# A change to a kernel

A Trainium2 kernel in raw Bass. Each change is traced through the code before it is run; then its result is given, and at the end why.

## The inputs

From the reference program:

~~~python
kernel_name = 'mk_gnn_preln_d2_gnn_r8_f19c20'
~~~

The reference program's inputs, by name, type and shape:

~~~text
x: float32 [6250, 128]
src: int32 [206250]
dst: int32 [206250]
edge_attr_64: float32 [206250, 64]
L0_gnn_W1: float32 [128, 128]
L0_gnn_b1: float32 [128]
L0_gnn_W2: float32 [128, 128]
L0_gnn_b2: float32 [128]
L1_gnn_u: float32 [64, 64]
L1_gnn_w1: float32 [256, 256]
L1_gnn_b1: float32 [256]
L1_gnn_w2: float32 [256, 256]
L1_gnn_b2: float32 [256]
L1_gnn_w3: float32 [256, 128]
L1_gnn_b3: float32 [128]
~~~

## The kernel

This version passes the check below. Parts that the changes do not touch are left out, as marked.

~~~python
import itertools
from contextlib import ExitStack
import concourse.bass as bass
from concourse import mybir
ALU = mybir.AluOpType
ACT = mybir.ActivationFunctionType
AX = mybir.AxisListType
F32 = mybir.dt.float32
F16 = mybir.dt.float16
I32 = mybir.dt.int32
I16 = mybir.dt.int16
P = 128
# ... lines 13 to 15 left out
NP = HI * P
# ... lines 17 to 34 left out
FETCHES = 2 * NB
AC = 10
AE = P * AC
# ... lines 38 to 44 stand in the diff
AK = 512 // AH
TURNS = AT // (AQ * AU)
UNITS_A = AU * TURNS
BW = 4
RB = 4
CR = 3
# ... lines 51 to 57 stand in the diff
PADC = 2
EP = E + P * PADC
SB = 7
SR = 160
RA = AE // SR
RT = 2 * RA
NSR = RT * AH
SKIP = -(-OVER // SR)
LEAD = SKIP * SR - OVER
FAR = 1e6
ABOVE = 30000.0
CLIP = 1000
SC1 = 4096.0
TOP = 16384.0
EPS = 1e-5
# ... lines 73 to 79 stand in the diff
            return ctx.enter_context(nc.sbuf_tensor(name, shape, dt))
        def ps(name, shape, ctx):
            return ctx.enter_context(nc.psum_tensor(name, shape, F32))
        def sem(name, ctx=top):
            return ctx.enter_context(nc.semaphore(name))
# ... lines 85 to 91 left out
        ident = sb("ident", [P, P], F32)
# ... lines 93 to 95 left out
        rounds_i = sb("rounds_i", [1, 2], I32)
# ... lines 97 to 103 left out
        agg = sb("agg", [2 * EF, NP + AW], F32)
        b1_sb = sb("b1_sb", [P, 1], F32)
        class Chain:
            def __init__(self, eng, s):
                self.eng, self.s, self.n = eng, s, 0
            def step(self, ins):
                self.n += 1
                ins.then_inc(self.s, 1)
            def wait(self):
                self.eng.wait_ge(self.s, self.n)
            def link(self, ins):
                self.step(ins)
                self.wait()
            def reuse(self, k, depth):
                if k >= depth:
                    self.eng.wait_ge(self.s, self.n - depth + 1)
# ... lines 120 to 127 left out
        def gate(eng, s, value):
            eng.wait_ge(s, value)
            eng.sem_inc(s_gate, 1)
        def inverse_root(ch, y, root, d, t):
            ch.link(nc.vector.reciprocal(y, root))
            ch.link(nc.vector.tensor_tensor(t, y, y, ALU.mult))
            ch.link(nc.vector.tensor_tensor(t, t, d, ALU.mult))
            ch.link(nc.vector.tensor_scalar(t, t, -0.5, 1.5, ALU.mult, ALU.add))
            ch.link(nc.vector.tensor_tensor(y, y, t, ALU.mult))
        def fetch_codes(pool, start, start_i, ql, indices, fetched, r, i, h):
            nc.gpsimd.tensor_copy(start_i[:, h, :], start[:, bass.ds(i * 4 + 2 * h, 2)]).then_inc(indices, 1)
            gate(pool, indices, r * NB + i * 2 + (h + 1))
            for k in range(2):
                nc.gpsimd.indirect_dma_start(
                    out=ql[:, h, k, :, :].rearrange("p s t -> p (s t)"), out_offset=None, in_=ql_d,
                    in_offset=bass.IndirectOffsetOnAxis(ap=start_i[:, h, k:k + 1], axis=0)).then_inc(fetched[h], 16)
        def subtract_codes(pool, ql, fetched, relative, r, i, h):
            gate(pool, fetched[h], r * (NB // 2 * 32) + i * 32 + 32)
            nc.gpsimd.tensor_tensor(
                ql[:, h, :, :, 0], ql[:, h, :, :, 0],
                pcode[:, bass.ds(i * 4 + 2 * h, 2)].unsqueeze(2).to_broadcast([TP, 2, P]), ALU.subtract
            ).then_inc(relative, 1)
            gate(pool, relative, (r * NB + i * 2 + h) * 2 + 1)
            nc.gpsimd.tensor_scalar(ql[:, h, :, :, 0], ql[:, h, :, :, 0], float(CLIP), None, ALU.min
                                    ).then_inc(relative, 1)
        held = {}
        def hold_rounds(eng, name, s_most):
            eng.wait_ge(s_most, 1)
            held[name] = eng.value_load(rounds_i[0:1, 0:1], min_val=1, max_val=ROUNDS)
# ... lines 157 to 161 left out
        with ExitStack() as pre:
            adst = sb("adst", [AH, 2, AE], I32, pre)
            heads = sb("heads", [AH, RT], F32, pre)
            spread = sb("spread", [AH, RT, AH], F32, pre)
# ... lines 166 to 176 left out
        with ExitStack() as ph:
# ... lines 178 to 200 left out
            rnd = sb("rnd", [1, 1], F32, ph)
            cap = sb("cap", [1, AROUNDS], F32, ph)
# ... lines 203 to 209 left out
            ones = sb("ones", [AH, P], F32, ph)
# ... lines 211 to 216 left out
            arows = sb("arows", [P, AU, AQ, AC, EF], F32, ph)
            hot = sb("ahot", [P, AS, HOT], F32, ph)
            arel = hot[0:AH, :, :].rearrange("q s n -> q (s n)")[:, 0:2 * AE].rearrange("q (t e) -> q t e", t=2)
            relT = sb("relT", [P, AT, AC], F32, ph)
            iota_w = sb("iota_w", [P, AW], F32, ph)
# ... lines 222 to 227 stand in the diff
            next_p = small_p[:, 0, 0:HI]
            mx_p = small_p[0:1, 0, 64:64 + HI]
            rank_p = ps("rank_p", [P, 512], ph)
            norm_p = rank_p[:, 0:1]
            fac_p = rank_p[0:HI, P:3 * P].rearrange("q (t p) -> q t p", p=P)
            HEADS = ((0, tp[:, 0, :]), (512, tp[:, 1, :]), (1024, rank_p[:, P:P + NSR - 1024]))
# ... lines 234 to 239 stand in the diff
            s_fac_d = sem("s_fac_d", ph)
            s_edges = sem("s_edges", ph)
            s_iota = sem("s_iota", ph)
# ... lines 243 to 257 left out
            s_small_p = sem("s_small_p", ph)
# ... lines 259 to 267 left out
            s_dve = sem("s_dve", ph)
            s_pad = sem("s_pad1", ph)
            s_x = sem("s_x1", ph)
            s_shift = sem("s_shift", ph)
            s_w = sem("s_w1", ph)
# ... lines 273 to 278 stand in the diff
            s_loaded = [sem(f"s_loaded{k}", ph) for k in range(AU)]
            s_hot = sem("s_hot", ph)
            s_summed = sem("s_summed", ph)
            s_turn = sem("s_turn", ph)
            s_moved = sem("s_moved", ph)
# ... lines 284 to 293 left out
            s_node = sem("s_node", ph)
            s_loops = sem("s_loops", ph)
            s_most = sem("s_most", ph)
# ... lines 297 to 303 stand in the diff
                with nc.allow_non_contiguous_dma(reason="one element of each row or tile, once"):
                    sp.dma_start(adst[0:AH - 1, 1, :], dst[AE - OVER:E - AE].rearrange("(q e) -> q e", e=2 * AE)[:, 0:AE]
                                 ).then_inc(s_adst, 16)
                    sp.dma_start(adst[1:AH, 0, :], dst[2 * AE - OVER:E].rearrange("(q e) -> q e", e=2 * AE)[:, 0:AE]
                                 ).then_inc(s_adst, 16)
                    sp.dma_start(adst[0:1, 0, :], dst[0:AE].rearrange("(q e) -> q e", q=1)).then_inc(s_adst, 16)
                    sp.dma_start(adst[AH - 1:AH, 1, :], dst[E - AE:E].rearrange("(q e) -> q e", q=1)).then_inc(s_adst, 16)
# ... lines 311 to 317 stand in the diff
                        with nc.allow_non_contiguous_dma(reason="the last edges, one per partition"):
                            sp.dma_start(to[0:ET, EC:EC + 1], of[P * EC:E].rearrange("(p c) -> p c", c=1)
                                         ).then_inc(s_edges, 16)
                def load_unit(r, i, k):
                    n = i * AU + k if r is None else (r * TURNS + i) * AU + k
                    if k == 0 and r is None:
                        at = max(i * (AU * AQ * AE) - OVER, 0)
                    elif k == 0:
                        at = sp.value_load(at_i[0:1, bass.ds(i, 1)], min_val=0, max_val=E - AE)
# ... lines 327 to 335 stand in the diff
                        for b in range(4):
                            load_nodes_part(b * 12, b * 12 + 12)
                        sp.wait_ge(s_pad, 1)
                        sp.dma_start(h[0:TAIL, HI - 1, :], x[(HI - 1) * P:N, :]).then_inc(s_x, 16)
                    elif n == AU + 2:
                        load_edges()
                    elif n == AU + 10:
                        rounds = attr_rounds(sp)
                sp.wait_ge(s_const, 4)
                with sp.If(rounds > 1):
                    with sp.Fori(1, rounds) as r:
                        with sp.Fori(0, TURNS) as i:
                            for k in range(AU):
# ... lines 349 to 355 left out
            def _(pool):
                nc.gpsimd.iota(rel[:, :], [[1, P]], base=0, channel_multiplier=-1,
                               allow_small_or_imprecise_dtypes=True).then_inc(s_iota, 1)
                nc.gpsimd.memset(ones[:, :], 1.0).then_inc(s_iota, 1)
                nc.gpsimd.iota(tgt[:, :], [[P, HI]], base=0, channel_multiplier=1,
                               allow_small_or_imprecise_dtypes=True).then_inc(s_targets, 1)
                nc.gpsimd.iota(at_i[:, :], [[AU * AQ * AE, TURNS]], base=-OVER, channel_multiplier=0,
# ... lines 363 to 369 stand in the diff
                nc.gpsimd.memset(agg[:, :], 0.0).then_inc(s_const, 1)
                nc.gpsimd.memset(cnt[:, HI:HI + 1], float(E)).then_inc(s_targets, 1)
                nc.gpsimd.memset(half[:, :], float(SR * NSR // 2 + LEAD - SR)).then_inc(s_targets, 1)
                nc.gpsimd.memset(qlpad[:, 0:PADC * 2:2], FAR).then_inc(s_pads, 1)
                nc.gpsimd.memset(qlpad[:, 1:PADC * 2:2], 0.0).then_inc(s_pads, 1)
                nc.gpsimd.iota(iota_mv[:, :], [[1, HI], [HI, PN]], base=0, channel_multiplier=0,
                               allow_small_or_imprecise_dtypes=True)
                nc.gpsimd.iota(iota_lo[:, :], [[1, P]], base=0, channel_multiplier=0,
                               allow_small_or_imprecise_dtypes=True)
                nc.gpsimd.iota(pcode[:, :], [[MV * TP, FETCHES]], base=0, channel_multiplier=MV,
                               allow_small_or_imprecise_dtypes=True)
                nc.gpsimd.iota(node_i[:, :, :], [[PN * TP, FETCHES], [1, PN]], base=0, channel_multiplier=PN,
# ... lines 382 to 387 stand in the diff
                    if k % SB == 0 and k >= RB * SB:
                        pool.wait_ge(s_recounted, k - (RB - 1) * SB)
                    nc.gpsimd.indirect_dma_start(
                        out=rows[:, k % (RB * SB), :], out_offset=None, in_=dst.rearrange("(r c) -> r c", c=1),
                        in_offset=bass.IndirectOffsetOnAxis(ap=row_i[:, k:k + 1], axis=0)).then_inc(s_rows[k // SB], 16)
                pool.wait_ge(s_bound, 3)
                nc.gpsimd.partition_all_reduce(bound[:, :], bound[:, :], P, bass.bass_isa.ReduceOp.max
                                               ).then_inc(s_bound, 1)
                pool.wait_ge(s_bound, 4)
                nc.gpsimd.tensor_scalar(inv2[:, :], bound[:, :], 1.0 / TOP, 1e-30, ALU.mult, ALU.max
# ... lines 398 to 411 left out
                    subtract_codes(pool, ql_1, fetched1, relative1, 0, 0, h)
                hold_rounds(pool, "pool", s_most)
# ... lines 414 to 427 stand in the diff
                        base_i[0:1, bass.ds(i * AU + k, 1), 0:AQ].rearrange("a u q -> a (u q)"),
                        engines=[mybir.EngineType.DVE], min_val=0, max_val=NP)
                    dve.wait_ge(s_summed, n + (AU + 1))
# ... lines 431 to 437 stand in the diff
                    nc.vector.tensor_tensor(g_lo[:, k:k + n, :], scaled[:, q % 2, 0:n, :], g_hi[:, k:k + n, :],
                                            ALU.subtract).then_inc(s_lo, 1)
                nc.vector.memset(h[:, HI - 1, :], 0.0).then_inc(s_pad, 1)
                dve.sem_inc(s_moved, AS * AQ)
                dve.wait_ge(s_iota, 1)
                nc.vector.tensor_scalar(below[:, :], rel[:, :], -1.0, None, ALU.is_equal)
                nc.vector.tensor_scalar(corner[:, :], rel[:, :], float(P - 1), None, ALU.is_equal)
                nc.vector.tensor_scalar(ident[:, :], rel[:, :], 0.0, None, ALU.is_equal).then_inc(s_iota, 1)
                ch.step(nc.vector.memset(inv[:, :], 1.0 / SC1))
# ... lines 447 to 454 stand in the diff
                ch_h.link(nc.vector.tensor_copy(heads[0:1, SKIP:RA], adst[0:1, 0, LEAD:AE - OVER:SR]))
# ... lines 456 to 461 stand in the diff
                dve.wait_ge(s_const, 4)
# ... lines 463 to 479 stand in the diff
                        continue
                    if 24 <= m < 24 + len(SPLIT):
# ... lines 482 to 484 left out
                    if m < HI // SB:
                        for k in range(m * SB, (m + 1) * SB):
                            ch.step(nc.vector.bn_stats(stats[:, k, :], h[:, k, :]))
                    elif m == 7:
                        ch.wait()
                        for k in range(HI):
                            ch.step(nc.vector.bn_aggr(mean_var[:, k, :], stats[:, k, :]))
                        ch.wait()
                        nc.vector.tensor_scalar(var[:, :], mean_var[:, :, 1], EPS, None, ALU.add).then_inc(s_var, 1)
                    elif m == 16:
                        dve.wait_ge(s_root, 1)
                        inverse_root(ch, rstd[:, :], root[:, :], var[:, :], tmp[:, :])
                        nc.vector.scalar_tensor_tensor(out=shift[:, :], in0=mean_var[:, :, 0], scalar=-1.0,
                                                       in1=rstd[:, :], op0=ALU.mult, op1=ALU.mult).then_inc(s_shift, 1)
                    elif m == 9:
                        dve.wait_ge(s_node, 2)
                        ch.step(nc.vector.tensor_scalar(hi_n[:, :, :], node_i[:, :, :], P.bit_length() - 1, None,
                                                        ALU.logical_shift_right))
                        ch.link(nc.vector.tensor_scalar(node_i[:, :, :], node_i[:, :, :], P - 1, None, ALU.bitwise_and))
                        nc.vector.tensor_copy(loops[:, :, :, 1], node_i[:, :, :]).then_inc(s_loops, 1)
                        nc.vector.tensor_tensor(loops[:, :, :, 0], turn_n[:, :, :], hi_n[:, :, :], ALU.add
                                                ).then_inc(s_loops, 1)
                    elif m == 8:
                        dve.wait_ge(s_w, 32)
                        nc.vector.tensor_tensor(square[:, :], W1_sb[:, :], W1_sb[:, :], ALU.mult).then_inc(s_square, 1)
                        nc.vector.memset(ones_p[:, :], 1.0).then_inc(s_square, 1)
                    elif m == 10:
                        dve.wait_ge(s_edges, 64)
                        for n, c in EDGES:
                            ch.step(nc.vector.tensor_scalar(hi_i[0:n, c], src_i[0:n, c], 7, None, ALU.logical_shift_right))
                        ch.wait()
                        for n, c in EDGES:
                            ch.step(nc.vector.tensor_scalar(src_i[0:n, c], src_i[0:n, c], P - 1, None, ALU.bitwise_and))
                        ch.wait()
                    elif m == 11:
                        for n, c in EDGES:
                            ch.step(nc.vector.tensor_copy(ql[0:n, c, 1], src_i[0:n, c]))
                            nc.vector.scalar_tensor_tensor(out=ql[0:n, c, 0], in0=dst_i[0:n, c], scalar=float(HI),
                                                           in1=hi_i[0:n, c], op0=ALU.mult, op1=ALU.add
                                                           ).then_inc(s_codes, 1)
                        ch.wait()
                    elif m == 19:
                        dve.wait_ge(s_recounted, HI)
                        ch.link(nc.vector.tensor_scalar(cnt2[:, :], sign2[:, :], 0.5, SR / 2.0, ALU.mult, ALU.add))
                        nc.vector.tensor_tensor(cnt[:, 0:HI], cnt[:, 0:HI], cnt2[:, :], ALU.add).then_inc(s_first, 1)
                    elif m == 21:
                        dve.wait_ge(s_small_p, 4)
                        nc.vector.tensor_copy(next_sb[:, :], next_p[:, :]).then_inc(s_next, 1)
                        dve.wait_ge(s_next, 1)
                        ch.link(nc.vector.tensor_tensor(deg[:, :], next_sb[:, :], cnt[:, 0:HI], ALU.subtract))
                        nc.vector.tensor_scalar(deg[:, :], deg[:, :], 1.0, 1.0, ALU.add, ALU.max).then_inc(s_var, 1)
                    elif m == 22:
                        dve.wait_ge(s_var, 2)
                        dve.wait_ge(s_root, 2)
                        inverse_root(ch, dis[:, :], droot[:, :], deg[:, :], dtmp[:, :])
                        dve.sem_inc(s_dis, 1)
                        ch.link(nc.vector.tensor_scalar(sdis[:, :], dis[:, :], SC1, None, ALU.mult))
                        nc.vector.tensor_tensor(slope[:, :], rstd[:, :], sdis[:, :], ALU.mult).then_inc(s_sdis, 1)
                        nc.vector.tensor_tensor(offset[:, :], shift[:, :], sdis[:, :], ALU.mult).then_inc(s_sdis, 1)
                    elif m == 23:
                        dve.wait_ge(s_small_p, 6)
                        nc.vector.tensor_copy(firstT[:, :], firstT_p[:, :]).then_inc(s_firstT, 1)
                        dve.wait_ge(s_firstT, 1)
                        ch.link(nc.vector.tensor_tensor(pairT[:, :], nextT_p[:, PN - 1:P:PN], firstT[:, 0:P:PN],
                                                        ALU.subtract))
                        nc.vector.tensor_reduce(mxT[:, :], pairT[:, :], AX.X, ALU.max).then_inc(s_mxT, 1)
                    elif m == 25:
                        dve.wait_ge(s_small_p, 7)
                        nc.vector.tensor_copy(disT[:, :], disT_p[:, :]).then_inc(s_disT, 1)
                    elif m == 26:
                        dve.wait_ge(s_small_p, 8)
                        ch.link(nc.vector.tensor_reduce(mx[:, 0:1], mx_p[:, :], AX.X, ALU.max))
                        ch.link(nc.vector.tensor_scalar(mx[:, 0:1], mx[:, 0:1], float(P - 1 + PN), None, ALU.add))
                        ch.link(nc.vector.tensor_copy(most_i[:, :], mx[:, 0:1]))
                        nc.vector.tensor_scalar(rounds_i[:, 0:1], most_i[:, :], P.bit_length() - 1, None,
                                                ALU.logical_shift_right).then_inc(s_most, 1)
                    elif m == 28:
                        dve.wait_ge(s_small_p, 9)
                        nc.vector.tensor_copy(pstart[:, :], start_p[:, :]).then_inc(s_pstart, 1)
                    elif m == 17:
                        dve.wait_ge(s_norm, 1)
                        ch_b = Chain(dve, s_bound)
                        ch_b.link(nc.vector.tensor_scalar(bound[:, :], b1_sb[:, :], -1.0, None, ALU.mult))
                        ch_b.link(nc.vector.tensor_tensor(bound[:, :], bound[:, :], b1_sb[:, :], ALU.max))
                        ch_b.link(nc.vector.scalar_tensor_tensor(out=bound[:, :], in0=norm[:, :], scalar=float(F) ** 0.5,
                                                                 in1=bound[:, :], op0=ALU.mult, op1=ALU.add))
                    elif m == 30:
                        dve.wait_ge(s_inv2, 1)
                        nc.vector.reciprocal(scale2[:, :], inv2[:, :])
                    elif m == 36:
# ... lines 575 to 591 stand in the diff
            def _(act):
                def count_rows(b):
                    for k in range(b * SB, (b + 1) * SB):
# ... lines 595 to 615 left out
                for f, (t, c, n) in enumerate(AFILL):
                    act.wait_ge(s_aturned, f + 1)
                    nc.scalar.copy(relT[:, t:AT:2, c:c + n].rearrange("p q c -> p c q"),
                                   tp[:, f % 2, 0:n * AH].rearrange("p (c q) -> p c q", q=AH)
                                   ).then_inc(s_akept, 1)
# ... lines 621 to 624 left out
                act.wait_ge(s_small_p, 2)
                for t in range(2):
                    for k in range(AQ):
                        n, q = divmod(2 * k + t, AQ)
                        nc.scalar.copy(base_i[:, n::2, q], base_p[:, t * AH + k:(t + 1) * AH:AQ]).then_inc(s_base, 1)
# ... lines 630 to 669 left out
                for q in range(len(SPLIT)):
                    scale(q)
                hold_rounds(act, "act", s_most)
# ... lines 673 to 701 stand in the diff
                pe.wait_ge(s_heads_f, 4)
                pe.wait_ge(s_akept, len(AFILL))
                for a, to in HEADS:
                    n = min(512, NSR - a)
# ... lines 706 to 712 stand in the diff
                        pe.wait_ge(s_heads_b, len(HEADS))
                        nc.tensor.matmul(norm_p[:, :], square[:, :], ones_p[:, :], start=True, stop=True
                                         ).then_inc(s_norm_p, 1)
                    elif m == 10:
                        rounds = attr_rounds(pe)
                    elif m == 18:
                        pe.wait_ge(s_shift, 1)
                        pe.wait_ge(s_norm, 1)
                        for k, of in enumerate((rstd, shift)):
                            nc.tensor.transpose(fac_p[:, k, :], of[:, :], ident[:, :]).then_inc(s_fac_p, 1)
                    elif m == 20:
                        pe.wait_ge(s_first, 1)
                        nc.tensor.matmul(next_p[:, :], below[:, :], cnt[:, 0:HI], start=True, stop=False)
                        nc.tensor.matmul(next_p[:, :], corner[:, :], cnt[:, 1:HI + 1], start=False, stop=True
                                         ).then_inc(s_small_p, 2)
                        nc.tensor.transpose(firstT_p[:, :], cnt[:, 0:HI], ident[:, :]).then_inc(s_small_p, 1)
                    elif m == 22:
                        pe.wait_ge(s_next, 1)
                        nc.tensor.transpose(nextT_p[:, :], next_sb[:, :], ident[:, :]).then_inc(s_small_p, 1)
                    elif m == 24:
                        pe.wait_ge(s_dis, 1)
                        pe.wait_ge(s_mxT, 1)
                        nc.tensor.transpose(disT_p[:, :], dis[:, :], ident[:, :]).then_inc(s_small_p, 1)
                        nc.tensor.transpose(mx_p[:, :], mxT[:, :], ident[0:HI, 0:HI]).then_inc(s_small_p, 1)
                    elif m == 27:
                        pe.wait_ge(s_startT, 16)
                        pe.wait_ge(s_disT, 1)
                        nc.tensor.transpose(start_p[:, :], startT[:, 0:TP * PN:PN], ident[0:FETCHES, 0:FETCHES]
                                            ).then_inc(s_small_p, 1)
                hold_rounds(pe, "pe", s_most)
                with pe.If(rounds > 1):
# ... lines 744 to 750 stand in the diff
        TURN = [NB - 2, NB - 1] + list(range(NB - 2))
        DONE = [BN * b // P for b in range(NB + 1)]
        UNITS = BG * GU
        WINDOWS = BG * GW
        M1, M2 = w1.shape[1] // P, w2.shape[1] // P
        assert M1 == M2 and DONE[NB] == HI
        KU = F + EF
# ... lines 758 to 770 left out
        with ExitStack() as first:
            code = sb("code", [P, 2, 2, BP, 2], F16, first)
            st = sb("st", [P, 2, GU, UP, P], F16, first)
# ... lines 774 to 785 left out
        assert cuts[-1] <= GU * UP * MV
# ... lines 787 to 789 left out
        w1u, dis_g = w1u[0:EF, :], dis_g[0:NB * 4, :]
# ... lines 791 to 795 left out
        u_sb = sb("u_sb", [EF, 1], F32)
# ... lines 797 to 805 left out
        with ExitStack() as ph:
# ... lines 807 to 873 left out
            def next_stage(eng, n):
                eng.drain()
                eng.sem_inc(s_stage, 1)
                eng.wait_ge(s_stage, 5 * n)
            class Rounds:
# ... lines 879 to 894 left out
                def gpsimd(self, pool, rounds):
                    def fetch(r, i, h):
                        gate(pool, self.turned, r * NB + i * 2 + (h + 1))
                        fetch_codes(pool, start_1, start_i1, ql_1, self.indices, self.fetched, r, i, h)
                    def subtract(r, i, h):
                        subtract_codes(pool, ql_1, self.fetched, self.relative, r, i, h)
                    def next_round(r):
                        nc.gpsimd.tensor_scalar(start_1[:, :], start_1[:, :], float(P), float(E), ALU.add, ALU.min
                                                ).then_inc(self.s_start, 1)
                        gate(pool, self.s_start, r + 2)
                    if self.layer == 1:
                        with pool.Fori(0, rounds) as r:
                            with pool.Fori(0, NB // 2 - 1) as i:
                                for h in range(2):
                                    fetch(r, i + 1, h)
                                    subtract(r, i + 1, h)
                            next_round(r)
                            for h in range(2):
                                fetch(r + 1, 0, h)
                                subtract(r + 1, 0, h)
                    else:
                        nc.gpsimd.tensor_copy(start_1[:, :], pstart[:, :]).then_inc(self.s_start, 1)
                        gate(pool, self.s_start, 1)
                        with pool.Fori(0, rounds) as r:
                            fetch(r, 0, 0)
                            with pool.Fori(0, NB // 2 - 1) as i:
                                fetch(r, i, 1)
                                subtract(r, i, 0)
                                fetch(r, i + 1, 0)
                                subtract(r, i, 1)
# ... lines 925 to 963 left out
                def scalar(self, act, rounds):
                    def take_codes(r, b):
                        gate(act, self.turned, r * NB + b + 3)
                        gate(act, self.hot_ready, (r * NB + b) * (BG * GU) + 1)
                        nc.scalar.copy(
                            code[:, bass.ds(b % 2, 1), :, :, :].rearrange("p a t w d -> p (a t w) d"),
                            code_p[:, :, :, :].rearrange("p t k w -> p (t k w)").unsqueeze(2)
                            .to_broadcast([P, 2 * BP, 2])).then_inc(self.codes_ready, 1)
# ... lines 972 to 1045 left out
            general = [Rounds(1), Rounds(2)]
            block = ph.enter_context(nc.Block(no_gpsimd_drain=True))
            @block.sync
            def _(sp):
                def load_weights():
                    sp.dma_start(W_sb[:, :], W2).then_inc(s_w, 16)
                    sp.dma_start(w1a[:, :], w1[0:F, :]).then_inc(s_w, 16)
                    for t in range(2):
                        sp.dma_start(w1b[t * EF:(t + 1) * EF, :], w1[F:KU, :]).then_inc(s_w, 16)
                    sp.dma_start(w1u[:, :], w1[KU:KU + EF, :]).then_inc(s_w, 16)
# ... lines 1056 to 1092 left out
                sp.dma_start(b1_row[:, :], b1.rearrange("(a n) -> a n", a=1).to_broadcast([P, F])).then_inc(s_row, 16)
# ... lines 1094 to 1119 left out
            def _(pool):
                def add_half(e):
# ... lines 1122 to 1130 left out
                    nc.gpsimd.tensor_scalar(out=h0[:, h, :, :], in0=h0[:, h, :, :], scalar1=0.0, scalar2=0.5,
                                            op0=ALU.max, op1=ALU.mult).then_inc(h_halved, 1)
# ... lines 1133 to 1200 left out
            def _(dve):
                def vectors():
                    nc.vector.tensor_scalar(scale_own[:, :], dis[:, :], inv[:, 0:1], None, ALU.mult).then_inc(s_ident, 1)
                    nc.vector.tensor_scalar(scale_next[:, :], dis[:, :], scale2[:, 0:1], None, ALU.mult
                                            ).then_inc(s_ident, 1)
                def small_vectors():
                    dve.wait_ge(s_small, 1)
                    dve.wait_ge(s_w, 16 * W_LOADS)
                    nc.vector.tensor_tensor(c1_sb[:, :], c1_sb[:, :], lin_p[:, 0, 0:M1], ALU.add).then_inc(s_c1, 1)
                    nc.vector.tensor_scalar(scale_out[0:GP, :], lin_p[0:GP, 1, 0:NB * 4], inv2[0:GP, 0:1], 0.5,
                                            ALU.mult, ALU.mult).then_inc(s_c1, 1)
                    nc.vector.tensor_scalar(b2_row[:, :], b2_row[:, :], 0.5, None, ALU.mult).then_inc(s_c1, 1)
# ... lines 1213 to 1225 left out
                def low(t):
                    c, n = DONE[t], DONE[t + 1] - DONE[t]
                    dve.wait_ge(hi_ready, t + 1)
                    nc.vector.tensor_tensor(g2[:, c:c + n, 1, :], uv[:, t % 2, 0:n, :], g2[:, c:c + n, 0, :],
                                            ALU.subtract).then_inc(lo_ready, 1)
                def join(e):
                    b, h = TURN[e], e % 2
                    dve.wait_ge(across_ready[h], 32 * (e // 2 + 1))
                    nc.vector.tensor_tensor(agg[:, b * BN:(b + 1) * BN], agg[:, b * BN:(b + 1) * BN],
                                            across[:, h, :], ALU.add).then_inc(joined, 1)
# ... lines 1236 to 1251 left out
                def finish(e):
                    b, h = TURN[e], e % 2
                    step = [0]
                    def link(ins):
                        step[0] += 1
                        ins.then_inc(s_chain, 1)
                        dve.wait_ge(s_chain, e * CHAIN + step[0])
# ... lines 1259 to 1262 left out
                    for k in range(GN4):
                        ins = nc.vector.scalar_tensor_tensor(
                            out=hl[0:GP, k, :], in0=lin_p[0:GP, k, :], scalar=scale_out[0:GP, b * 4 + k:b * 4 + k + 1],
                            in1=b2_row[0:GP, :], op0=ALU.mult, op1=ALU.add).then_inc(t_ready, 1)
# ... lines 1267 to 1273 left out
                    dve.wait_ge(s_chain, e * CHAIN + step[0])
# ... lines 1275 to 1277 left out
                    dve.wait_ge(s_chain, e * CHAIN + step[0])
# ... lines 1279 to 1301 left out
                    dve.sem_inc(s_chain, CHAIN - step[0])
# ... lines 1303 to 1306 left out
                nc.vector.tensor_copy(ident16[:, :], ident[:, :]).then_inc(s_ident, 1)
# ... lines 1308 to 1357 left out
            def _(act):
                def take_codes(b):
# ... lines 1360 to 1362 left out
                    nc.scalar.copy(
                        code[:, b % 2, :, :, :].rearrange("p t w d -> p (t w) d"),
                        code_p[:, :, :, :].rearrange("p t k w -> p (t k w)").unsqueeze(2)
                        .to_broadcast([P, 2 * BP, 2])).then_inc(codes_ready, 1)
# ... lines 1367 to 1712 left out
~~~

## The check

Each version is built for the chip and then run in the instruction-level simulator with its race detector on. The run must end, and the outputs must be finite and agree with the reference within bounds. A version can fail by a data race, a semaphore race, a deadlock, NaN or inf, wrong values, a read of memory that it has not written, or a refusal by the build. The simulator fills memory that was never written with NaN and refuses most reads of bytes that still belong to an earlier tile.

## Change 1, to the kernel above

~~~diff
--- before.py
+++ after.py
@@ -38,7 +38,10 @@
 AT = -(-E // AE)
 OVER = AT * AE - E
 AH = AT // 2
-AW = 44
+AB = AC // 2
+AV = 29
+AO = 15
+AW = AO + AV
 AQ = 3
 AU = 6
 AS = 3
@@ -51,7 +54,8 @@
 GB = 5
 SPLIT = [(k, min(GB, HI - k)) for k in range(0, HI, GB)]
 EF = 64
-HOT = AQ * AC * AW + EF - AW
+HOT = AQ * AC * EF
+QS = 128
 EC = E // P
 ET = E - P * EC
 EDGES = ((P, slice(0, EC)), (ET, slice(EC, EC + 1)))
@@ -73,7 +77,7 @@
 ROUNDS = -(-E // P) + 1
 AROUNDS = -(-NP // AW)
 assert RA * SR == AE and SKIP < RA and 0 < LEAD < SR and 1024 < NSR <= 1408 and NP < ABOVE
-assert OVER % AC == 0 and 0 < OVER < AE and TURNS * AQ * AU == AT and AU % AS == 0
+assert OVER % AB == 0 and P * AB < OVER < AE and 2 * AB == AC and TURNS * AQ * AU == AT and AU % AS == 0
 def build(nc, x, src, dst, attr, W1, b1, W2, b2, u, w1, c1, w2, c2, w3, c3, out):
     with ExitStack() as top:
         def sb(name, shape, dt, ctx=top):
@@ -222,6 +226,8 @@
             base_i = sb("base_i", [1, UNITS_A, BW], I32, ph)
             at_i = sb("at_i", [1, TURNS], I32, ph)
             base_q = sb("base_q", [AH, 2], F32, ph)
+            reach_q = sb("reach_q", [AH, 2], F32, ph)
+            reach = sb("reach", [1, 1], F32, ph)
             tp = ps("tp1", [P, 2, 512], ph)
             agg_p = ps("agg_p", [P, AS, 512], ph)
             small_p = ps("small_p", [P, 2, 512], ph)
@@ -234,6 +240,7 @@
             last_p = small_p[0:1, 0, 256:256 + AT]
             firstT_p, nextT_p, disT_p = (small_p[0:HI, 1, k * P:(k + 1) * P] for k in range(3))
             base_p = small_p[0:1, 1, 0:AT]
+            reach_p = small_p[0:1, 0, 0:AT]
             start_p = small_p[0:TP, 1, 3 * P:3 * P + FETCHES]
             s_fac_p = sem("s_fac_p", ph)
             s_facT = sem("s_facT", ph)
@@ -273,6 +280,8 @@
             s_adst = sem("s_adst", ph)
             s_base = sem("s_base", ph)
             s_arel = sem("s_arel", ph)
+            s_reach = sem("s_reach", ph)
+            s_zero = sem("s_zero", ph)
             s_aturned = sem("s_aturned", ph)
             s_akept = sem("s_akept", ph)
             s_rounds = sem("s_rounds", ph)
@@ -297,7 +306,7 @@
             AFILL = [(t, c, min(AK, AC - c)) for t in range(2) for c in range(0, AC, AK)]
             def attr_rounds(eng):
                 eng.wait_ge(s_rounds, 1)
-                return eng.value_load(rounds_i[0:1, 1:2], min_val=1, max_val=AROUNDS)
+                return eng.value_load(rounds_i[0:1, 1:2], min_val=1, max_val=AROUNDS + 1)
             block = ph.enter_context(nc.Block(no_gpsimd_drain=True))
             @block.sync
             def _(sp):
@@ -311,7 +320,7 @@
                 def load_nodes_part(a, b):
                     sp.dma_start(h[:, a:b, :], x[a * P:b * P, :].rearrange("(c p) f -> p c f", p=P)).then_inc(s_x, 16)
                 def load_edges():
-                    sp.wait_ge(s_arel, 2)
+                    sp.wait_ge(s_arel, 4)
                     sp.wait_ge(s_heads_p, len(HEADS))
                     for to, of in ((dst_i, dst), (src_i, src)):
                         sp.dma_start(to[:, 0:EC], of[0:P * EC].rearrange("(p c) -> p c", p=P)).then_inc(s_edges, 16)
@@ -327,9 +336,9 @@
                     gate(sp, s_summed, n + 1)
                     for q, m in ((0, 1), (1, AQ - 1)) if k == 0 else ((0, AQ),):
                         first = at if k == 0 and q == 0 else i * (AU * AQ * AE) + ((k * AQ + q) * AE - OVER)
-                        sp.dma_start(arows[:, k, q:q + m, :, :].rearrange("p q c f -> p q (c f)"),
-                                     attr[bass.ds(first, m * AE), :].rearrange("(q p c) f -> p q (c f)", q=m, p=P)
-                                     ).then_inc(s_loaded[k], 16)
+                        sp.dma_start(arows[:, k, q:q + m, :, :].rearrange("p q (s c) f -> p (q s) (c f)", s=2),
+                                     attr[bass.ds(first, m * AE), :]
+                                     .rearrange("(q p c) f -> p q (c f)", q=m * 2, p=P)).then_inc(s_loaded[k], 16)
                 for n in range(UNITS_A):
                     load_unit(None, n // AU, n % AU)
                     if n == AU - 1:
@@ -363,7 +372,7 @@
                                allow_small_or_imprecise_dtypes=True).then_inc(s_const, 1)
                 nc.gpsimd.iota(iota_w[:, :], [[1, AW]], base=0, channel_multiplier=0,
                                allow_small_or_imprecise_dtypes=True).then_inc(s_const, 1)
-                nc.gpsimd.iota(cap[:, :], [[AW, AROUNDS]], base=0, channel_multiplier=0,
+                nc.gpsimd.iota(cap[:, :], [[AW, AROUNDS]], base=-AO, channel_multiplier=0,
                                allow_small_or_imprecise_dtypes=True).then_inc(s_const, 1)
                 pool.wait_ge(s_const, 1)
                 nc.gpsimd.memset(at_i[:, 0:1], 0).then_inc(s_const, 1)
@@ -382,6 +391,9 @@
                                allow_small_or_imprecise_dtypes=True).then_inc(s_node, 1)
                 nc.gpsimd.iota(turn_n[:, :, :], [[0, FETCHES], [HI, PN]], base=0, channel_multiplier=0,
                                allow_small_or_imprecise_dtypes=True).then_inc(s_node, 1)
+                pool.wait_ge(s_akept, len(AFILL))
+                for k in range(AS):
+                    nc.gpsimd.memset(hot[:, k, :].rearrange("p (e n) -> p e n", n=EF)[:, :, AV:EF], 0.0).then_inc(s_zero, 1)
                 for k in range(HI):
                     if k % SB == 0:
                         pool.wait_ge(s_rows_i, k // SB + 1)
@@ -414,14 +426,14 @@
             @block.vector
             def _(dve):
                 ch = Chain(dve, s_dve)
-                def make_hot(r, i, k):
+                def make_hot(r, i, k, width):
                     n = (r * TURNS + i) * AU + k
                     dve.wait_ge(s_summed, n + 4)
                     nc.vector.tensor_tensor(
-                        hot[:, k % AS, 0:AQ * AC * AW].rearrange("p (e n) -> p e n", n=AW),
-                        iota_w[:, :].unsqueeze(1).to_broadcast([P, AQ * AC, AW]),
+                        hot[:, k % AS, :].rearrange("p (e n) -> p e n", n=EF)[:, :, 0:width],
+                        iota_w[:, 0:width].unsqueeze(1).to_broadcast([P, AQ * AC, width]),
                         relT[:, bass.ds((i * AU + k) * AQ, AQ), :].rearrange("p q c -> p (q c)")
-                        .unsqueeze(2).to_broadcast([P, AQ * AC, AW]), ALU.is_equal).then_inc(s_hot, 1)
+                        .unsqueeze(2).to_broadcast([P, AQ * AC, width]), ALU.is_equal).then_inc(s_hot, 1)
                 def add_unit(r, i, k):
                     n = (r * TURNS + i) * AU + k
                     _, at = nc.values_load_multi_w_load_instructions(
@@ -431,7 +443,7 @@
                     for q in range(AQ):
                         dve.wait_ge(s_moved, n * AQ + (q + AS * AQ))
                         nc.vector.tensor_tensor(agg[:, bass.ds(at[q], AW)], agg[:, bass.ds(at[q], AW)],
-                                                agg_p[:, k % AS, q * EF:q * EF + AW], ALU.add).then_inc(s_moved, 1)
+                                                agg_p[:, k % AS, q * QS:q * QS + AW], ALU.add).then_inc(s_moved, 1)
                 def low_part(q):
                     k, n = SPLIT[q]
                     dve.wait_ge(s_hi, q + 1)
@@ -447,8 +459,10 @@
                 dve.wait_ge(s_adst, 64)
                 ch.link(nc.vector.tensor_copy(base_q[:, :], adst[:, :, 0]))
                 for t in range(2):
-                    nc.vector.tensor_scalar(arel[:, t, :], adst[:, t, :], base_q[:, t:t + 1], None, ALU.subtract
-                                            ).then_inc(s_arel, 1)
+                    nc.vector.tensor_scalar(arel[:, t, 0:AE // 2], adst[:, t, 0:AE // 2], base_q[:, t:t + 1], None,
+                                            ALU.subtract).then_inc(s_arel, 1)
+                    nc.vector.tensor_scalar(arel[:, t, AE // 2:AE], adst[:, t, AE // 2:AE], base_q[:, t:t + 1],
+                                            float(AO), ALU.subtract, ALU.subtract).then_inc(s_arel, 1)
                 ch_h = Chain(dve, s_heads_f)
                 ch_h.link(nc.vector.tensor_copy(heads[:, :].rearrange("q (t k) -> q t k", t=2), adst[:, :, 0:AE:SR]))
                 ch_h.step(nc.vector.memset(heads[0:1, 0:SKIP], ABOVE))
@@ -456,6 +470,10 @@
                 ch_h.step(nc.vector.tensor_tensor(
                     spread[:, :, :], heads[:, :].unsqueeze(2).to_broadcast([AH, RT, AH]),
                     ident[0:AH, 0:AH].unsqueeze(1).to_broadcast([AH, RT, AH]), ALU.mult))
+                dve.wait_ge(s_arel, 4)
+                ch.link(nc.vector.tensor_tensor(reach_q[:, :], arel[:, :, AE // 2 - 1], arel[:, :, AE - 1], ALU.max))
+                nc.vector.scalar_tensor_tensor(out=reach_q[:, :], in0=arel[:, :, AE // 2], scalar=-1000.0,
+                                               in1=reach_q[:, :], op0=ALU.mult, op1=ALU.max).then_inc(s_reach, 1)
                 dve.wait_ge(s_targets, 3)
                 nc.vector.tensor_scalar(tgt[:, :], tgt[:, :], -0.5, None, ALU.add).then_inc(s_halfway, 1)
                 dve.wait_ge(s_small_p, 2)
@@ -463,17 +481,21 @@
                 ch.link(nc.vector.tensor_reduce(mx[:, 1:2], last_p[:, :], AX.X, ALU.max))
                 ch.link(nc.vector.tensor_scalar(cap[:, :], cap[:, :], mx[:, 1:2], None, ALU.is_le,
                                                 ALU.add, accum_out=rnd[:, :]))
-                nc.vector.tensor_copy(rounds_i[:, 1:2], rnd[:, :]).then_inc(s_rounds, 1)
+                ch.link(nc.vector.tensor_reduce(reach[:, :], reach_p[:, :], AX.X, ALU.max))
+                ch.link(nc.vector.scalar_tensor_tensor(out=rnd[:, :], in0=reach[:, :], scalar=float(AV), in1=rnd[:, :],
+                                                       op0=ALU.is_ge, op1=ALU.mult))
+                nc.vector.tensor_scalar(rounds_i[:, 1:2], rnd[:, :], 1.0, None, ALU.add).then_inc(s_rounds, 1)
                 dve.wait_ge(s_akept, len(AFILL))
-                ch.link(nc.vector.memset(relT[0:OVER // AC, 1, :], FAR))
-                ch.link(nc.vector.memset(hot[:, :, AQ * AC * AW:HOT], 0.0))
-                make_hot(0, 0, 0)
-                make_hot(0, 0, 1)
+                ch.step(nc.vector.memset(relT[:, 1, 0:AB], FAR))
+                ch.link(nc.vector.memset(relT[0:(OVER - P * AB) // AB, 1, AB:AC], FAR))
+                dve.wait_ge(s_zero, AS)
+                make_hot(0, 0, 0, AV)
+                make_hot(0, 0, 1, AV)
                 dve.wait_ge(s_base, 2 * AQ)
                 dve.wait_ge(s_const, 5)
                 for n in range(UNITS_A):
                     if n + 2 < UNITS_A:
-                        make_hot(0, (n + 2) // AU, (n + 2) % AU)
+                        make_hot(0, (n + 2) // AU, (n + 2) % AU, AV)
                     add_unit(0, n // AU, n % AU)
                     m = n - 2 * AU
                     if m < 0:
@@ -575,17 +597,25 @@
                         rounds = attr_rounds(dve)
                         hold_rounds(dve, "dve", s_most)
                 with dve.If(rounds > 1):
+                    dve.wait_ge(s_moved, UNITS_A * AQ + AS * AQ)
+                    nc.vector.memset(agg[:, :], 0.0).then_inc(s_turn, 1)
+                    nc.vector.tensor_scalar(relT[:, :, AB:AC], relT[:, :, AB:AC], float(AO), None, ALU.add
+                                            ).then_inc(s_turn, 1)
+                    nc.vector.tensor_scalar(iota_w[:, :], iota_w[:, :], float(-AW), None, ALU.add).then_inc(s_turn, 1)
+                    nc.vector.tensor_scalar(base_i[:, :, 0:AQ], base_i[:, :, 0:AQ], -AW, None, ALU.add
+                                            ).then_inc(s_turn, 1)
+                    dve.wait_ge(s_turn, 4)
                     with dve.Fori(1, rounds) as r:
                         nc.vector.tensor_scalar(iota_w[:, :], iota_w[:, :], float(AW), None, ALU.add).then_inc(s_turn, 1)
                         nc.vector.tensor_scalar(base_i[:, :, 0:AQ], base_i[:, :, 0:AQ], AW, NP, ALU.add, ALU.min
                                                 ).then_inc(s_turn, 1)
-                        gate(dve, s_turn, r * 2)
+                        gate(dve, s_turn, r * 2 + 4)
                         with dve.Fori(0, TURNS) as i:
-                            make_hot(r, i, 0)
-                            make_hot(r, i, 1)
+                            make_hot(r, i, 0, AW)
+                            make_hot(r, i, 1, AW)
                             for k in range(AU):
                                 if k + 2 < AU:
-                                    make_hot(r, i, k + 2)
+                                    make_hot(r, i, k + 2, AW)
                                 add_unit(r, i, k)
                 dve.wait_ge(s_moved, UNITS_A * AQ + AS * AQ)
             @block.scalar
@@ -673,29 +703,35 @@
             @block.tensor
             def _(pe):
                 pe.sem_inc(s_summed, AU)
-                def sum_unit(r, i, k):
+                def sum_unit(r, i, k, general):
                     n = (r * TURNS + i) * AU + k
                     gate(pe, s_loaded[k], (r * TURNS + i + 1) * (32 if k == 0 else 16))
                     gate(pe, s_hot, n + 1)
                     gate(pe, s_moved, n * AQ + AQ)
                     for q in range(AQ):
                         for c in range(AC):
-                            e = (q * AC + c) * AW
+                            e = (q * AC + c) * EF
+                            to, width = q * QS, EF
+                            if not general:
+                                to, width = q * QS + c // AB * AO, EF + AO if c < 2 else EF
                             t = c % 2 * EF
-                            ins = nc.tensor.matmul(agg_p[t:t + EF, k % AS, q * EF:(q + 1) * EF], arows[:, k, q, c, :],
-                                                   hot[:, k % AS, e:e + EF], start=(c < 2), stop=(c >= AC - 2))
+                            ins = nc.tensor.matmul(agg_p[t:t + EF, k % AS, to:to + width], arows[:, k, q, c, :],
+                                                   hot[:, k % AS, e:e + width], start=(c < 2), stop=(c >= AC - 2))
                     ins.then_inc(s_summed, 1)
                 pe.wait_ge(s_iota, 3)
                 for f, (t, c, n) in enumerate(AFILL):
-                    pe.wait_ge(s_arel, t + 1)
+                    pe.wait_ge(s_arel, 2 * (t + 1))
                     if f >= 2:
                         pe.wait_ge(s_akept, f - 1)
                     for k in range(n):
                         ins = nc.tensor.transpose(tp[:, f % 2, k * AH:(k + 1) * AH],
-                                                  arel[:, t, :].rearrange("q (p c) -> q c p", c=AC)[:, c + k, :],
+                                                  arel[:, t, :].rearrange("q (s p c) -> q s c p", s=2, c=AB)
+                                                  [:, (c + k) // AB, (c + k) % AB, :],
                                                   ident[0:AH, 0:AH])
                     ins.then_inc(s_aturned, 1)
+                pe.wait_ge(s_reach, 1)
                 for t in range(2):
+                    nc.tensor.transpose(reach_p[:, t * AH:(t + 1) * AH], reach_q[:, t:t + 1], ident[0:AH, 0:AH])
                     nc.tensor.transpose(last_p[:, t * AH:(t + 1) * AH], arel[:, t, AE - 1:AE], ident[0:AH, 0:AH])
                     nc.tensor.transpose(base_p[:, t * AH:(t + 1) * AH], base_q[:, t:t + 1], ident[0:AH, 0:AH]
                                         ).then_inc(s_small_p, 1)
@@ -706,7 +742,7 @@
                     nc.tensor.matmul(to[:, 0:n], ones[:, :], spread[:, :, :].rearrange("q r m -> q (r m)")[:, a:a + n],
                                      start=True, stop=True).then_inc(s_heads_p, 1)
                 for n in range(UNITS_A):
-                    sum_unit(0, n // AU, n % AU)
+                    sum_unit(0, n // AU, n % AU, False)
                     m = n - 2 * AU
                     if m == 9:
                         pe.wait_ge(s_square, 2)
@@ -744,7 +780,7 @@
                     with pe.Fori(1, rounds) as r:
                         with pe.Fori(0, TURNS) as i:
                             for k in range(AU):
-                                sum_unit(r, i, k)
+                                sum_unit(r, i, k, True)
                 pe.wait_ge(s_norm_p, 1)
         operand_ctx.close()
         GP, GN4 = BN // 4, 4
~~~

### Trace

1. Hunks in order.
- Constants: `AB = AC // 2` = 5, `AV` = 29, `AO` = 15, `AW` still 44, `HOT = AQ * AC * EF` = 1920, `QS` = 128.
- The assert requires P*AB = 640 < OVER < 1280.
- New SBUF `reach_q`, `reach`; new PSUM view `reach_p` (small_p bank 0); new semaphores `s_reach`, `s_zero`.
- `attr_rounds` maximum is AROUNDS+1; `load_edges` waits for `s_arel` 4; the `arows` DMA splits each tile in two halves.
- Pool: `cap` base becomes -AO, and there are new memsets of `hot` columns AV..EF after `s_akept`.
- Vector: `make_hot` width, `add_unit` stride QS, four `arel` writes, reach, rounds, FAR padding, and a preamble to the general rounds.
- PE: `sum_unit` general/narrow, half-wise transposes, reach transposes.

2. Sizes. NSR = 2*8*AH lies in (1024, 1408], so AH is 65 to 88, AK = 512//AH is 5 to 7, and AC = 10 gives two chunks for each t: `len(AFILL)` = 4. `arel` is the first 2560 of the 5760 flat elements of `hot` on partitions 0..AH-1: all of slot 0 and the first 640 of slot 1. The growth of `hot` is 3*580*4 = 6960 bytes a partition; the total cannot be formed from the printed lines.

3. Layout of `arows` and `relT`. The DMA puts edge s*640 + p*5 + c at partition p, column s*5+c. The transposes use `"q (s p c) -> q s c p"` with `[(c + k) // AB, (c + k) % AB]`, the same mapping. Padding: the first OVER edges of tile 1 are duplicates, the first half is wholly FAR and (OVER-640)/5 partitions of the second half are. Consistent.

4. Narrow sum. For c=0, q=0: e=0, to=0, width 79. For c=5: to=15, width 64, columns 15..78. For q=2, c=1: e = 21*64 = 1344, end 1423, inside 1920. Does the 79-wide read bring the next edge's hot columns into the result? They land in to+64..to+78, and `add_unit` reads only to..to+43. For q=2 the end is 256+79 = 335, within the 512-column bank. Start flags for q=1 clear the bank's bits, but the q=0 group is complete by then, and its data stays. Values agree.

5. Reach and rounds. Second-half `arel` has 15 subtracted again, so both halves must stay in [0, 29). `reach_q` takes both maxima and -1000 times the first of the second half, which catches negatives. `rnd` counts 44k-15 <= max-15, multiplied by reach>=29, plus 1. The general loop runs windows 0..rnd-1: iota_w and base_i are stepped back by AW first, then forward for r=1. `relT` gets 15 back. `s_turn` is 4 before the loop, then 2 per trip: gate r*2+4 gives 6 at r=1. These match.

6. Who touches the `arel` bytes late? Writer, new on the Pool queue: `pool.wait_ge(s_akept, len(AFILL))`, then `nc.gpsimd.memset(hot[:, k, :].rearrange("p (e n) -> p e n", n=EF)[:, :, AV:EF], 0.0)`. It zeroes, in each slot, flat offsets whose remainder mod 64 is 29..63, on all partitions.
Readers of `arel`: the AFILL transposes; on Vector `nc.vector.tensor_tensor(reach_q[:, :], arel[:, :, AE // 2 - 1], arel[:, :, AE - 1], ALU.max)`; on PE `nc.tensor.transpose(last_p[...], arel[:, t, AE - 1:AE], ...)`.
Offsets: t=0 edge 639 is 9*64+63; edge 1279 is 19*64+63, both in slot 0. For t=1, edge 639 is flat 1919, slot 0 remainder 63; edge 1279 is flat 2559, slot 1 offset 639, remainder 63. All four are zeroed by the memsets, so the bytes overlap exactly.

7. Does `s_akept` = 4 order those readers first? It comes from ScalarE copies that wait for `s_aturned` f+1, which PE posts at the last transpose of each AFILL chunk. In PE's code `pe.wait_ge(s_reach, 1)` and the `last_p` transposes come after the whole AFILL loop. So `s_akept` 4 covers only the AFILL transposes. Vector's reach instructions signal `s_reach`, and neither Pool nor the ScalarE loop waits for it.
Could an omitted ScalarE line before the copies add this order? For f=2 PE waits `s_akept` 1 before continuing, so a ScalarE wait for `s_small_p` ahead of the copies would stop everything, and the copy loop itself shows only `s_aturned`. A wait for `s_reach` there would need unseen lines to have been changed, but the diff touches none of them.
Pool's own lines from its start through the memsets are all printed: its other waits are on `s_const`. The two accesses are therefore unordered. The Trainium skill's big-picture page says the engines run in parallel and synchronise only through semaphores, and unsynced concurrent access to the same memory is a hazard.

8. Is a later wait a substitute? `dve.wait_ge(s_zero, AS)` stands before `make_hot`, after Vector's wait for `s_small_p` 2; it orders Vector's writes behind the memset, not the memset behind the reads. The earlier version made its tail memset on Vector behind `s_small_p`, when `last_p` was done. Moving the clear to Pool lost that order.

9. Remaining places. `reach_p` in bank 0 is written before the base transposes that raise `s_small_p` and read after 2; `next_p` reuses it only after `s_first`, posted by Vector later. The `agg` clear waits for all `s_moved`. Vector's two reach instructions are linked through `ch`. No cyclic wait appears: Pool needs `s_akept`, whose chain needs `adst`, `s_iota` and `s_arel`, and Pool posts its `s_iota` and `s_const` increments earlier.

10. Weighing. The arithmetic of the narrow and general paths holds. The Pool memsets against the PE `last_p` transposes and the Vector reach read share bytes with no semaphore path on any schedule. If the memset lands first, reach could also read zeros, but the unordered access would be met before that. The forecast is a data race on `hot`/`arel`.

Verdict before the run: it fails with a data race (chance of passing: 5 in 100).

### Result

The version failed with a data race.

~~~text
RaceCondition: Single-core race (core 0)
WRITE(ahot) without proper synchronization with prior op READ(ahot) which is DVE instruction #15, but this WRITE is only synchronized with DVE instructions through #10.
Prior Instruction I-632 : DVE TensorTensor wait:S[s_arel]>=4 out=[dt.float32@reach_q_set:[[2, 81], [1, 2]]] in=[dt.float32@ahot_set+639:[[5760, 81], [1280, 2]], dt.float32@ahot_set+1279:[[5760, 81], [1280, 2]]] op=AluOpType.max  update:S[s_dve]++1
Current Instruction I-395 :  PL Memset wait:S[s_akept]>=4 out=[dt.float32@ahot_set+29:[[5760, 128], [64, 30], [1, 35]]] mode=Const constant=0  update:S[s_zero]++1
~~~

## Trying a fix

Step 7 found this: I-632 is the Vector max of step 6, reading `ahot` offset 639, and I-395 the Pool memset, waiting only on `s_akept` 4. The repair must also cover the `last_p` transposes; `s_small_p` 2 follows both, through PE's wait for `s_reach`.

~~~diff
--- before.py
+++ after.py
@@ -393,4 +393,5 @@
                                allow_small_or_imprecise_dtypes=True).then_inc(s_node, 1)
                 pool.wait_ge(s_akept, len(AFILL))
+                pool.wait_ge(s_small_p, 2)
                 for k in range(AS):
                     nc.gpsimd.memset(hot[:, k, :].rearrange("p (e n) -> p e n", n=EF)[:, :, AV:EF], 0.0).then_inc(s_zero, 1)
~~~

Both late readers of `arel` now finish before the memsets. PE reaches count 2 with nothing that Pool posts after its new wait, so no cycle appears in the printed lines. The later increments of `s_small_p` come from the same PE queue, after the two counted, so the count stays safe. No space is added. The remaining risk is a second fault in the preamble or the narrow sums that the early stop hid. Chance of passing: 84 in 100.

The patched version passed the check.

The run confirms that one wait, `pool.wait_ge(s_small_p, 2)`, closes the reported race and that the patched version passes; it was not run on a chip. No run tested the `last_p` pair alone, which no message named. The patch cures the fault and keeps the clears on Pool. It gives up their overlap with the reach instructions and with the reach, `last_p` and `base_p` transposes. The printed lines show no other place to mend.

## Why change 1 failed

The deciding rule, that engines synchronise only through semaphores, is the Trainium skill's, from its big-picture page; the pair is in the message. A wait on `s_akept` orders Pool after what precedes those increments and after nothing later on Vector or PE.

Before the change, the tail clear and the `make_hot` writes over `arel` stood in Vector's own code behind its wait for `s_small_p` 2, so the `last_p` transposes, the only late readers then, had finished; the reach reads came with the change.

A chip is exposed too: a memset landing first would put zeros into the maxima that feed `reach` and into `last_p`, and could drop general rounds (not run).

The trace in hindsight. Steps 6 and 7 decided it, and both hold. Step 6's list of readers leaves out the second reach instruction, which reads offsets 640 and 1920; their remainder is 0, so the memsets do not touch them. The recounts hold: 2559 - 1920 = 639, 3*580*4 = 6960, 1344 + 79 = 1423, and the gate of 6 at r=1. The message's 81 partitions give AK = 6 and four chunks.

Step 7 excluded an unseen ScalarE wait by argument, since lines before the copies are left out; the result settles that doubt for the Vector read. The PE race of step 10 was not reported, but the patched version orders it with its `s_small_p` wait. Its pass also agrees with step 9, which found no cyclic wait, and with step 10's finding on the arithmetic, though nothing printed shows whether the run entered the general rounds.

To carry over. When a clear of a shared buffer moves to another engine, list every reader of the aliased view, including ones added in the same change, and check that the semaphore awaited follows each reader and not merely the writes and some of the reads.
